# A change to a kernel

A Trainium2 kernel in raw Bass. Each change is traced through the code before it is run; then its result is given, and at the end why.

## The inputs

From the reference program:

~~~python
kernel_name = 'mk_seq_postln_d1_jaxref_r4_68da40'
~~~

The reference program's inputs, by name, type and shape:

~~~text
L0_attn_x: float32 [8, 2048, 256]
L0_attn_q_w: float32 [256, 256]
L0_attn_q_b: float32 [256]
L0_attn_k_w: float32 [256, 256]
L0_attn_k_b: float32 [256]
L0_attn_v_w: float32 [256, 256]
L0_attn_v_b: float32 [256]
L0_attn_conv_w: float32 [256, 1, 3]
L0_attn_conv_b: float32 [256]
L0_attn_out_w: float32 [256, 256]
L0_attn_out_b: float32 [256]
L0_ffn_ln_gamma: float32 [256]
L0_ffn_ln_beta: float32 [256]
L0_ffn_fc1_q: int32 [256, 1024]
L0_ffn_fc1_scales: float32 [2, 1024]
L0_ffn_fc1_bias: float32 [1024]
L0_ffn_fc2_q: int32 [1024, 256]
L0_ffn_fc2_scales: float32 [8, 256]
L0_ffn_fc2_bias: float32 [256]
~~~

## The kernel

This version passes the check below. Parts that the changes do not touch are left out, as marked.

~~~python
from contextlib import ExitStack
import concourse.bass as bass
from concourse import mybir
F32 = mybir.dt.float32
F32R = mybir.dt.float32r
I32 = mybir.dt.int32
ALU = mybir.AluOpType
ACT = mybir.ActivationFunctionType
AX = mybir.AxisListType
P = 128
B, N, C = 8, 2048, 256
H, D = 16, 16
NK = N // 2
F = 1024
QB = 512
NB = B * N // QB
BPB = N // QB
CC = C // P
FC = F // P
TT = QB // P
KB = QB // 2
KT = NK // P
G = 4
HG = H // G
KROWS = 3 * D
HALF = P // 2
VC = 2 * D
DEN = NB * H // P
STEPS = G * KT
LEAD = 12
EPS = 1e-5
# ... lines 32 to 35 left out
def build_layer(nc, x, wq_t, wk_t, wv_t, wo_t, w1_q, w2_q, cols, rows, out):
    x_blk = x.rearrange("(n t p) c -> n p t c", t=TT, p=P)
    out_blk = out.rearrange("(n t p) c -> n p t c", t=TT, p=P)
    scratch = lambda name, shape: nc.dram_tensor(name, shape, F32, kind="Internal").ap()
    q_hi_d, q_lo_d = scratch("q_hi_d", [NB, C, QB]), scratch("q_lo_d", [NB, C, QB])
    k_hi_d, k_lo_d = scratch("k_hi_d", [B, C, NK]), scratch("k_lo_d", [B, C, NK])
    v_d = scratch("v_d", [B, NK, H * VC])
    o_d = scratch("o_d", [NB, H, VC, QB])
    rden_d = scratch("rden_d", [NB, H, QB])
    all_dens = o_d.rearrange("n h c t -> (n h) c t")[:, D, :].rearrange("(k p) t -> k p t", p=P)
    all_rdens = rden_d.rearrange("n h t -> (n h) t").rearrange("(k p) t -> k p t", p=P)
    with ExitStack() as whole:
        keep = lambda name, shape, dt=F32: whole.enter_context(nc.sbuf_tensor(name, shape, dt))
        col = keep("col", [P, NCOLS])
        ident = keep("ident", [P, P])
        wo = keep("wo", [P, CC, C])
        w1_hi, w1_lo = keep("w1_hi", [P, CC, F], F32R), keep("w1_lo", [P, CC, F], F32R)
        w2_hi, w2_lo = keep("w2_hi", [P, FC, C], F32R), keep("w2_lo", [P, FC, C], F32R)
        b1, b1_half = keep("b1", [P, FC]), keep("b1_half", [P, FC])
        ob = keep("ob", [P, TT, C])
        b2_half = keep("b2_half", [P, TT, C])
# ... lines 57 to 71 stand in the diff
    ctx = ExitStack()
    sb = lambda name, shape, dt=F32: ctx.enter_context(nc.sbuf_tensor(name, shape, dt))
    ps = lambda name, shape: ctx.enter_context(nc.psum_tensor(name, shape, F32))
    sem = lambda name: ctx.enter_context(nc.semaphore(name))
    return ctx, sb, ps, sem
def load_q(sp, e, n, g):
    for h in range(2):
        for r, src in enumerate((e["q_hi_d"], e["q_hi_d"], e["q_lo_d"])):
            heads = src[n][g * HG * D:(g + 1) * HG * D, :].rearrange("(a h d) t -> h d a t", h=2, d=D)
            at = h * HALF + r * D
            sp.dma_start(e["q_s"][g][at:at + D, :, :].bitcast(F32), heads[h]).then_inc(e["q_loaded"][g], 16)
def load_kv(sp, e, b, g):
    for h in range(2):
        for r, src in enumerate((e["k_hi_d"], e["k_lo_d"], e["k_hi_d"])):
            heads = src[b][g * HG * D:(g + 1) * HG * D, :].rearrange("(a h d) t -> h d a t", h=2, d=D)
            at = h * HALF + r * D
# ... lines 88 to 93 stand in the diff
    ctx, sb, ps, sem = stage(nc)
    with ctx:
        row = sb("row", [1, S1_R])
        w1_int, w2_int = sb("w1_int", [P, CC, F], I32), sb("w2_int", [P, FC, C], I32)
        w1_s, w2_s = sb("w1_s", [P, CC, F]), sb("w2_s", [P, FC, C])
        w1_f, w2_f = sb("w1_f", [P, CC, F]), sb("w2_f", [P, FC, C])
# ... lines 100 to 102 left out
        ob_ps, b2_ps, b1_ps = ps("ob_ps", [P, C]), ps("b2_ps", [P, C]), ps("b1_ps", [P, FC])
        small_loaded, w1_loaded, w2_loaded, wo_loaded, wqkv_loaded = (
            sem(n) for n in ("small_loaded", "w1_loaded", "w2_loaded", "wo_loaded", "wqkv_loaded"))
        consts, masked, vb_up, bias_up, filled = (sem(n) for n in ("consts", "masked", "vb_up", "bias_up", "filled"))
        w1_up, w2_up, scaled, full_up, hi_up, b1_done = (
            sem(n) for n in ("w1_up", "w2_up", "w2_scaled", "full_up", "w_hi_up", "b1_done"))
# ... lines 109 to 111 left out
        block = ctx.enter_context(nc.Block())
        @block.sync
        def _(sp):
            by_row = lambda a: a.rearrange("(a p) n -> p a n", p=P)
            sp.dma_start(col[:, :], e["cols"]).then_inc(small_loaded, 16)
            sp.dma_start(w1_int[:, :, :], by_row(e["w1_q"])).then_inc(w1_loaded, 16)
            for c in range(CC):
                scales = e["rows"][:, S1_R + c * F:S1_R + (c + 1) * F]
                sp.dma_start(w1_s[:, c, :], scales.to_broadcast([P, F])).then_inc(w1_loaded, 16)
            sp.dma_start(row[:, :], e["rows"][:, 0:S1_R]).then_inc(small_loaded, 16)
            sp.dma_start(w2_int[:, :, :], by_row(e["w2_q"])).then_inc(w2_loaded, 16)
            for k in (0, FH):
                scales = e["rows"][:, S2_R + k * C:S2_R + (k + FH) * C]
                sp.dma_start(w2_s[:, k:k + FH, :].rearrange("p a n -> p (a n)"), scales.to_broadcast([P, FH * C]))\
                    .then_inc(w2_loaded, 16)
            sp.dma_start(wo[:, :, :], by_row(e["wo_t"])).then_inc(wo_loaded, 16)
            for name in ("wq", "wk", "wv"):
                sp.dma_start(e[name][:, :, :], by_row(e[name + "_t"])).then_inc(wqkv_loaded, 16)
            sp.wait_ge(wqkv_loaded, 3 * 16)
        @block.gpsimd
        def _(pool):
            pool.memset(ones[:, :], 1.0).then_inc(consts, 1)
            pool.memset(half[:, :], 0.5).then_inc(consts, 1)
            pool.memset(minus_half[:, :], -0.5).then_inc(consts, 1)
            pool.memset(ident[:, :], 0.0).then_inc(masked, 1)
            pool.wait_ge(masked, 1)
            pool.affine_select(out=ident[:, :], in_=ident[:, :], compare_op=ALU.not_equal, fill=1.0, base=0,
                               pattern=[[-1, P]], channel_multiplier=1).then_inc(masked, 1)
            pool.wait_ge(masked, 2)
            for g in range(G):
                for h in range(2):
                    pool.memset(e["k_s"][g][h * HALF + 2 * D:(h + 1) * HALF, :, :].bitcast(F32), 1.0)\
                        .then_inc(masked, 1)
            pool.wait_ge(masked, 2 + 2 * G)
            for i, (full, hi, lo) in enumerate(pieces):
                pool.wait_ge(hi_up, i + 1)
                pool.tensor_tensor(lo, full, hi.bitcast(F32), ALU.subtract)
        @block.scalar
        def _(act):
            act.wait_ge(w2_loaded, 3 * 16)
            for k in (0, FH):
                nc.scalar.activation(w2_s[:, k:k + FH, :], w2_s[:, k:k + FH, :], ACT.Copy, scale=0.25)\
                    .then_inc(scaled, 1)
        @block.tensor
        def _(pe):
            pe.wait_ge(consts, 3)
            pe.wait_ge(small_loaded, 2 * 16)
            pe.matmul(b2_ps[:, :], half[:, :], row[:, B2_R:B2_R + C], start=True, stop=True).then_inc(bias_up, 1)
            pe.wait_ge(w1_up, CC)
            for f in range(FC):
                for c in range(CC):
                    last = pe.matmul(b1_ps[:, f:f + 1], w1_f[:, c, f * P:(f + 1) * P], col[:, BE_C + c:BE_C + c + 1],
                                     start=c == 0, stop=c == CC - 1)
            last.then_inc(b1_done, 1)
            pe.wait_ge(vb_up, CC)
            pe.wait_ge(wo_loaded, 16)
            for c in range(CC):
                pe.matmul(ob_ps[:, :], vb_wide[:, c, :], wo[:, c, :], start=c == 0, stop=False)
            pe.matmul(ob_ps[:, :], ones[0:1, :], row[:, OB_R:OB_R + C], start=False, stop=True).then_inc(bias_up, 1)
        @block.vector
        def _(dve):
            dve.wait_ge(consts, 3)
            dve.wait_ge(small_loaded, 2 * 16)
            for c in range(CC):
                dve.tensor_scalar(vb_wide[:, c, :], ones[:, :], col[:, VB_C + c:VB_C + c + 1], None,
                                  ALU.mult).then_inc(vb_up, 1)
            dve.tensor_scalar(qb_scaled[:, :], col[:, QB_C:QB_C + CC], float(D) ** -0.5, None, ALU.mult)
            dve.wait_ge(w1_loaded, (1 + CC) * 16)
            for c in range(CC):
                dve.scalar_tensor_tensor(out=w1_f[:, c, :], in0=w1_int[:, c, :], scalar=-128.0, in1=w1_s[:, c, :],
                                         op0=ALU.add, op1=ALU.mult).then_inc(w1_up, 1)
            for c in range(CC):
                dve.wait_ge(w1_up, c + 1)
                dve.tensor_scalar(w1_g[:, c, :], w1_f[:, c, :], col[:, GA_C + c:GA_C + c + 1], None,
                                  ALU.mult).then_inc(full_up, 1)
            for c in range(CC):
                dve.wait_ge(full_up, c + 1)
                dve.tensor_copy(pieces[c][1], pieces[c][0]).then_inc(hi_up, 1)
            for i, k in enumerate((0, FH)):
                dve.wait_ge(scaled, i + 1)
                dve.scalar_tensor_tensor(out=w2_f[:, k:k + FH, :], in0=w2_int[:, k:k + FH, :], scalar=-128.0,
                                         in1=w2_s[:, k:k + FH, :], op0=ALU.add, op1=ALU.mult).then_inc(full_up, 1)
            for i in range(CC, CC + 2):
                dve.wait_ge(full_up, i + 1)
                dve.tensor_copy(pieces[i][1], pieces[i][0]).then_inc(hi_up, 1)
            dve.wait_ge(bias_up, 2)
            dve.tensor_copy(b2_half[:, :, :], b2_ps[:, :].unsqueeze(1).to_broadcast([P, TT, C]))
            dve.tensor_copy(ob[:, :, :], ob_ps[:, :].unsqueeze(1).to_broadcast([P, TT, C]))
            dve.wait_ge(b1_done, 1)
            dve.tensor_tensor(b1[:, :], b1_ps[:, :], col[:, B1_C:B1_C + FC], ALU.add).then_inc(filled, 1)
            dve.wait_ge(filled, 1)
            dve.tensor_scalar(b1_half[:, :], b1[:, :], 0.5, None, ALU.mult)
def project(nc, e):
    x_blk, col, ident, wq, wk, wv, qb_scaled = (
        e[k] for k in ("x_blk", "col", "ident", "wq", "wk", "wv", "qb_scaled"))
    q_hi_d, q_lo_d, k_hi_d, k_lo_d, v_d = (e[k] for k in ("q_hi_d", "q_lo_d", "k_hi_d", "k_lo_d", "v_d"))
    ctx, sb, ps, sem = stage(nc)
    with ctx:
        two = range(2)
        x_in = [sb(f"x_in{j}", [P, TT, C]) for j in range(BPB)]
# ... lines 212 to 232 left out
        block = ctx.enter_context(nc.Block())
# ... lines 234 to 244 left out
            def load(b, j):
                sp.dma_start(x_in[j][:, :, :], x_blk[BPB * b + j]).then_inc(x_loaded[j], 16)
# ... lines 247 to 284 left out
        def _(pe):
            def turn(b, j):
                m, i = BPB * b + j, j % 2
                pe.wait_ge(x_loaded[j % BPB], 16 * (b + j // BPB + 1))
                for c in range(CC):
                    pe.wait_ge(xt_up, CC * m + c + 1)
                    for t in range(TT):
                        last = pe.transpose(xt_ps[c][:, t * P:(t + 1) * P], x_in[j % BPB][:, t, c * P:(c + 1) * P],
                                            ident[:, :])
                    last.then_inc(turned, 1)
            def products(b, j):
                m, i = BPB * b + j, j % 2
                pe.wait_ge(xt_up, CC * m + 2 * CC)
                for h in range(CC):
                    pe.wait_ge(q_up, CC * m + h + 1)
                    for c in range(CC):
                        last = pe.matmul(q_ps[h][:, :], wq[:, c, h * P:(h + 1) * P], x_t[i][:, c, 1:QB + 1],
# ... lines 302 to 305 left out
                for h in range(CC):
                    for c in range(CC):
                        last = pe.matmul(k_ps[:, h, :], wk[:, c, h * P:(h + 1) * P], conv[i][:, c, :],
# ... lines 309 to 311 left out
                for t in range(KB // P):
                    for c in range(CC):
                        last = pe.matmul(v_ps[:, t, :], conv[i][:, c, t * P:(t + 1) * P], wv[:, c, :],
# ... lines 315 to 319 left out
        def _(act):
            def turned_out(b, j):
                m, i = BPB * b + j, j % 2
                act.wait_ge(q_mm, 1 + CC * m)
                act.wait_ge(edge_up, 1 + m)
                for c in range(CC):
                    act.wait_ge(turned, CC * m + c + 1)
                    nc.scalar.activation(x_t[i][:, c, 1:QB + 1], xt_ps[c][:, :], ACT.Copy).then_inc(xt_up, 1)
            def products_out(b, j):
                m, i = BPB * b + j, j % 2
                act.wait_ge(lo_up, 1 + 2 * m)
                for h in range(CC):
                    act.wait_ge(q_mm, 1 + CC * m + h + 1 + CC)
                    nc.scalar.activation(q_f[i][:, h, :], q_ps[h][:, :], ACT.Identity,
                                         bias=qb_scaled[:, h:h + 1], scale=float(D) ** -0.5).then_inc(q_up, 1)
                act.wait_ge(k_mm, m + 1)
                for h in range(CC):
                    nc.scalar.activation(k_f[i][:, h, :], k_ps[:, h, :], ACT.Identity,
                                         bias=col[:, KB_C + h:KB_C + h + 1]).then_inc(k_up, 1)
                act.wait_ge(stored[i], 1 + BPB * ST // 2 * b + ST * (j // 2))
                act.wait_ge(v_mm, 1 + m + 2)
                nc.scalar.activation(v_f[i][:, :, :, 0:D], v_ps[:, :, :].rearrange("p t (h d) -> p t h d", h=H),
                                     ACT.Copy).then_inc(v_up, 2)
            act.sem_inc(xt_up, CC)
            act.sem_inc(q_up, CC)
            act.wait_ge(ones_up, 2)
            turned_out(0, 0)
            each_block(act, turned_out, products_out)
        @block.vector
        def _(dve):
# ... lines 350 to 380 left out
        @block.gpsimd
        def _(pool):
            for i in two:
                pool.memset(v_f[i][:, :, :, :], 1.0).then_inc(ones_up, 1)
            with pool.Fori(0, B) as b:
                for j in range(BPB):
                    m, i = BPB * b + j, j % 2
                    pool.wait_ge(stored[i], 1 + BPB * ST // 2 * b + ST * (j // 2))
                    pool.wait_ge(hi_up, 2 * m + 1)
                    pool.tensor_tensor(q_lo[i][:, :, :], q_f[i][:, :, :], q_hi[i][:, :, :].bitcast(F32),
                                       ALU.subtract).then_inc(lo_up, 1)
                    pool.wait_ge(hi_up, 2 * m + 2)
                    pool.tensor_tensor(k_lo[i][:, :, :], k_f[i][:, :, :], k_hi[i][:, :, :].bitcast(F32),
                                       ALU.subtract).then_inc(lo_up, 1)
# ... lines 395 to 400 stand in the diff
        RING = 3
        probs = [sb(f"probs{i}", [P, HG, QB]) for i in two]
        half_max = [sb(f"half_max{i}", [P, 2, 2 * TT, 2]) for i in two]
# ... lines 404 to 410 stand in the diff
        m_loaded = [sem(f"m_loaded{g}") for g in groups]
        o_stored = [sem(f"o_stored{i}") for i in two]
        first_mm, first_used, maxed, turned, row_up = (
            sem(n) for n in ("first_mm", "first_used", "maxed", "max_turned", "row_up"))
        scored, exped, pv_done, o_up = (sem(n) for n in ("scored", "exped", "pv_done", "o_up"))
        den_loaded, rden_up, rden_stored = sem("early_den_loaded"), sem("early_rden_up"), sem("early_rden_stored")
# ... lines 417 to 422 stand in the diff
            return score_ps[(4 * s + u + (s - AFTER + KT) // KT) % RING]
        assert (4 * STEPS + G) % RING == 0
        block = ctx.enter_context(nc.Block())
        @block.sync
        def _(sp):
            def load_max(n, g):
                sp.wait_ge(row_up, 1 + G * n + g + 1)
                sp.wait_ge(begun, 1)
                for h in half_rows:
                    at = h * HALF + KROWS
                    row = q_s[g][at:at + 1, :, :].rearrange("p a (t q) -> p (a t) q", t=TT)
                    sp.dma_start(row.bitcast(F32), max_row[g % 2][h * 2 * TT:(h + 1) * 2 * TT, :].bitcast(F32))\
                        .then_inc(m_loaded[g], 16)
            def one_block(n, refill, next_kv):
                for g in groups:
                    if g + 1 < G:
                        load_max(n, g + 1)
                    elif refill:
                        load_max(n + 1, 0)
                    if refill:
                        if next_kv is None:
                            sp.wait_ge(scored, 4 * (STEPS * n + KT * (g + 1)))
                        else:
                            sp.wait_ge(pv_done, STEPS * n + KT * (g + 1) + 2)
                            sp.wait_ge(begun, 1)
                            load_kv(sp, e, next_kv, g)
# ... lines 449 to 460 stand in the diff
                load_q(sp, e, 0, g)
            load_max(0, 0)
            with sp.Fori(0, B - 1) as b:
                for j in range(BPB):
                    one_block(BPB * b + j, True, b + 1 if j == BPB - 1 else None)
            for j in range(BPB - 1):
                one_block(BPB * (B - 1) + j, True, None)
            for i in two:
# ... lines 469 to 478 stand in the diff
        @block.tensor
        def _(pe):
            def first(n, part, u):
                g, r = part // KT % G, part % KT
                n1 = n + part // STEPS
# ... lines 484 to 489 left out
                if h == 0:
                    pe.wait_ge(first_used, 2 * (STEPS * n + part) + keys + 1)
                at = slice(h * HALF, h * HALF + KROWS)
                done = pe.matmul(first_ps[keys][:, h, :], q_s[g][at, a, t * P:(t + 1) * P],
# ... lines 494 to 502 left out
            def score(n, s, u, more):
                n, s = (n + 1, 0) if s == STEPS else (n, s)
                g, t, a, h = s // KT, s % KT, u // 2, u % 2
                if t == 0 and u == 0:
                    pe.wait_ge(m_loaded[g], 1 + ML * (n + 1))
                behind_turn = t == AFTER
                if behind_turn and u == 2 and (more or s + KT - 2 < STEPS):
                    pe.wait_ge(row_up, 1 + G * n + g + 2)
                near = behind_turn and u < 2
                pe.wait_ge(exped, 4 * (STEPS * n + s) + u + 1 + near)
                at = slice(h * HALF, h * HALF + KROWS + 1)
                pe.matmul(bank(s, u)[:, :], k_s[g][at, a, t * P:(t + 1) * P],
                          q_s[g][at, a, :], start=True, stop=True).then_inc(scored, 1)
            def weigh(n, s):
                g, t = s // KT, s % KT
                if t == 0:
                    pe.wait_ge(o_up, 1 + G * n + g)
                pe.wait_ge(exped, 4 * (STEPS * n + s + 1) + RING)
                for h in range(HG):
# ... lines 522 to 527 stand in the diff
                    follow = more or s + 1 < STEPS
                    if follow:
                        score(n, s + 1, 0, more)
                        score(n, s + 1, 1, more)
                    if ahead:
                        first(n, s + LEAD, 0)
                        first(n, s + LEAD, 1)
                    if follow:
                        score(n, s + 1, 2, more)
                    if ahead:
                        first(n, s + LEAD, 2)
                        first(n, s + LEAD, 3)
                    if follow:
                        score(n, s + 1, 3, more)
# ... lines 542 to 547 stand in the diff
                for u in range(4):
                    first(0, part, u)
                if part - LEAD == TURN - KT:
                    turn_max(0, part - LEAD)
            for u in range(4):
                score(0, 0, u, True)
# ... lines 554 to 559 stand in the diff
                n, s = (n + 1, 0) if s == STEPS else (n, s)
                k = STEPS * n + s
                act.wait_ge(pv_done, k + 1)
                for u in range(HG):
                    act.wait_ge(scored, 4 * k + u + 1)
                    nc.scalar.activation(probs[s % 2][:, u, :], bank(s, u)[:, :], ACT.Exp).then_inc(exped, 1)
            def one_block(n, more):
                for s in range(STEPS):
                    if more or s + 1 < STEPS:
                        exps(n, s + 1)
                    if s % KT == KT - 1:
                        g = s // KT
                        act.wait_ge(o_stored[g % 2], 1 + OS * 2 * n + OS * (g // 2))
                        act.wait_ge(pv_done, STEPS * n + s + 1 + 2)
                        nc.scalar.activation(o_sb[g % 2][:, :], pv_ps[:, :], ACT.Copy).then_inc(o_up, 1)
            act.sem_inc(pv_done, 2)
            exps(0, 0)
# ... lines 577 to 582 stand in the diff
                g, r = part // KT % G, part % KT
                t, a = r // 2, r % 2
                for keys in half_rows:
                    dve.wait_ge(first_mm, 2 * (STEPS * n + part) + keys + 1)
                    dve.reduce_max(half_max[g % 2][:, :, a * TT + t, keys], first_ps[keys][:, :, :], AX.X)\
                        .then_inc(first_used, 1)
                if r == KT - 1:
                    dve.wait_ge(first_used, 2 * (STEPS * n + part + 1) + 2)
                    halves = half_max[g % 2][:, :, :, :].rearrange("p h c k -> p (h c) k")
                    dve.tensor_reduce(neg_max[g % 2][:, :], halves, AX.X, ALU.max, negate=True)\
                        .then_inc(maxed, 1)
            def rows(n, s):
                g = (s - TURN) // KT + 1
                n, g = (n + 1, 0) if g == G else (n, g)
                slot, full = (g - 2, n + 1) if g >= 2 else (g + 2, n)
# ... lines 598 to 603 stand in the diff
                        maxima(n, s + LEAD)
                    if s % KT == TURN and (more or s + KT < STEPS):
                        rows(n, s)
            for part in range(LEAD):
                maxima(0, part)
                if part - LEAD == TURN - KT:
                    rows(0, part - LEAD)
            with dve.Fori(0, NB - 1) as n:
                one_block(n, True)
# ... lines 613 to 665 stand in the diff
            def __init__(self, i, k):
                self.i, self.k, self.n = i, k, UNROLL * i + 2 + k
            def has(self, d):
                return not isinstance(self.i, int) or 0 <= self.n + d < NB
            def buf(self, d, count=2):
# ... lines 671 to 679 stand in the diff
            for n in range(2 + UNROLL * TURNS, LAST + 1):
# ... lines 681 to 714 stand in the diff
        def _(pe):
            def project_out(n, j):
                pe.wait_ge(attn_up, n + 1)
                pe.wait_ge(r1_up, 1 + 2 * n)
                for t in range(TT):
                    for c in range(CC):
                        last = pe.matmul(proj_ps[t // 2][:, t % 2, :], num[j][:, c, t * P:(t + 1) * P], wo[:, c, :],
                                         start=c == 0, stop=c == CC - 1)
                    if t % 2:
                        last.then_inc(proj_mm, 1)
            def turn_hidden(n):
                pe.wait_ge(hid_up, 1 + TT * n + TT)
                pe.wait_ge(hlo_up, 1 + CC * n)
                for c in range(CC):
                    for t in range(TT):
                        last = pe.transpose(ht_ps[c][:, t * P:(t + 1) * P], hid[:, t, c * P:(c + 1) * P], ident[:, :])
                    last.then_inc(ht_mm, 1)
            def fc1(n, f):
# ... lines 733 to 737 left out
                for i, (w, h, c) in enumerate(pairs):
                    last = pe.matmul(fc1_ps[f % 2][:, :], w[:, c, cut], h[:, c, :], start=i == 0,
                                     stop=i == len(pairs) - 1)
                last.then_inc(fc1_mm, 1)
            def fc2(n, j, part):
                if part == 0:
                    pe.wait_ge(alo_up, FC * n + FC + RING)
                    pe.wait_ge(r3_up, 1 + 2 * n)
                t, half = part // 2, part % 2
                cut = slice(t * P, (t + 1) * P)
                for f in range(half * FC // 2, (half + 1) * FC // 2):
                    for i, (a, w) in enumerate(((a_hi, w2_hi), (a_hi, w2_lo), (a_lo, w2_hi))):
                        last = pe.matmul(fc2_ps[t // 2][:, t % 2, :], a[j][:, f, cut], w[:, f, :],
                                         start=f == 0 and i == 0, stop=f == FC - 1 and i == 2)
                if part % 4 == 3:
                    last.then_inc(fc2_mm, 1)
            def body(r):
                n = r.n
                for f in range(FC):
                    if r.has(0):
                        fc1(n, f)
                    if f == 0 and r.has(1):
                        project_out(n + 1, r.buf(1))
                    if f == FC - 1 and r.has(1):
                        turn_hidden(n + 1)
                    if r.has(-1):
                        for part in {FC - 2: (), FC - 1: (FC - 2, FC - 1)}.get(f, (f,)):
                            fc2(n - 1, r.buf(-1), part)
            rounds(pe, body)
        @block.scalar
        def _(act):
            def hidden_hi(n):
                act.wait_ge(fc1_mm, 1 + FC * n)
                for c in range(CC):
                    act.wait_ge(ht_mm, 1 + CC * n + c + 1)
                    nc.scalar.activation(h_hi[:, c, :], ht_ps[c][:, :], ACT.Copy).then_inc(hhi_up, 1)
            def before_silu(n, f):
                act.wait_ge(act_up, FC * n + f + 1)
                act.wait_ge(fc1_mm, 1 + FC * n + f + 1)
                nc.scalar.activation(tanh[f % 2][:, :], fc1_ps[f % 2][:, :], ACT.Tanh,
                                     bias=b1_half[:, f:f + 1], scale=0.5).then_inc(pre_up, 1)
                nc.scalar.activation(y[f % 2][:, :], fc1_ps[f % 2][:, :], ACT.Identity,
                                     bias=b1[:, f:f + 1]).then_inc(pre_up, 1)
            def normalise(n, k, src, dst, up):
                act.wait_ge(shifted[k], n + 1)
                for t in range(TT):
                    nc.scalar.activation(dst[:, t, :], src[:, t, :], ACT.Identity, bias=shift[k][:, t:t + 1],
                                         scale=rstd[k][:, t:t + 1]).then_inc(up, 1)
            def body(r):
                n = r.n
                for f in range(FC):
                    if r.has(0):
                        before_silu(n, f)
                    if f == 2 and r.has(-2):
                        act.wait_ge(out_stored[r.buf(-2)], 1 + 16 * r.pair(-2))
                        normalise(n - 2, 2, r3, y_out[r.buf(-2)], y_up)
                    if f == 4 and r.has(1):
                        act.wait_ge(ht_mm, 1 + CC * n + CC)
                        normalise(n + 1, 1, x1, hid, hid_up)
                if r.has(1):
                    hidden_hi(n + 1)
            act.sem_inc(pre_up, 4)
            act.sem_inc(act_up, 2)
            rounds(act, body)
        @block.vector
        def _(dve):
            def statistics(n, k, src):
                for t in range(TT):
                    dve.bn_stats(stats[k][:, t, :], src[:, t, :]).then_inc(st[k], 1)
                dve.drain()
                for t in range(TT):
                    dve.bn_aggr(mv[k][:, t, :], stats[k][:, t, :]).then_inc(st[k], 1)
                dve.wait_ge(st[k], SN * n + 2 * TT)
                dve.tensor_scalar(var_e[k][:, :], mv[k][:, :, 1], EPS, None, ALU.add).then_inc(st[k], 1)
            def mean_shift(n, k):
                dve.wait_ge(pw[k], n + 1)
                dve.scalar_tensor_tensor(out=shift[k][:, :], in0=mv[k][:, :, 0], scalar=-1.0, in1=rstd[k][:, :],
                                         op0=ALU.mult, op1=ALU.mult).then_inc(shifted[k], 1)
            def normalise_1(n):
                dve.wait_ge(pw[0], n + 1)
                dve.wait_ge(hid_up, 1 + TT * n)
                for t in range(TT):
                    dve.tensor_scalar(x1[:, t, :], r1[:, t, :], mv[0][:, t, 0:1], rstd[0][:, t:t + 1],
                                      ALU.subtract, ALU.mult).then_inc(x1_up, 1)
# ... lines 822 to 848 left out
            def body(r):
# ... lines 850 to 862 left out
                if r.has(1):
                    dve.wait_ge(x1b_up, 1 + n + 1)
# ... lines 865 to 868 left out
                if r.has(1):
                    dve.wait_ge(x1_up, TT * n + 2 * TT)
                    statistics(n + 1, 1, x1)
# ... lines 872 to 874 left out
                tile(4)
                tile(5)
                tile(6)
                if r.has(1):
# ... lines 879 to 887 stand in the diff
                pool.wait_ge(st[k], SN * (n + 1))
                pool.tensor_tensor(rstd[k][:, :], var_e[k][:, :], minus_half[:, :], ALU.pow).then_inc(pw[k], 1)
            def lower(n, j, f):
                pool.wait_ge(ahi_up, FC * n + f + 1)
                pool.tensor_tensor(a_lo[j][:, f, :], act_f[f % RING][:, :], a_hi[j][:, f, :].bitcast(F32), ALU.subtract)\
                    .then_inc(alo_up, 1)
            def body(r):
                n = r.n
                tile = (lambda f: lower(n, r.buf(0), f)) if r.has(0) else (lambda f: None)
# ... lines 897 to 950 left out
~~~

## The check

Each version is built for the chip and then run in the instruction-level simulator with its race detector on. The run must end, and the outputs must be finite and agree with the reference within bounds. A version can fail by a data race, a semaphore race, a deadlock, NaN or inf, wrong values, a read of memory that it has not written, or a refusal by the build. The simulator fills memory that was never written with NaN and refuses most reads of bytes that still belong to an earlier tile. The race detector takes semaphore waits and drains, with what follows from them, as order. Queue order serves between TensorE's matmuls and transposes, except in the row-tile case below; on another engine it does not order a compute instruction's write after an earlier compute instruction's read, whatever the distance. It also counts as data races, when nothing orders them, two engines on one PSUM bank and 32-partition quadrant, reads included; two matmuls from different row tiles of one tiling mode into one bank and quadrant; and two Pool instructions in which different Q7 cores both read or both write the same 16 partitions, the cores being counted from each operand's start partition. A wait on an engine's compute instruction covers its earlier compute instructions. Most reads of SBUF or PSUM bytes last written under another tensor's name are refused, padding included.

## Change 1, to the kernel above

~~~diff
--- before.py
+++ after.py
@@ -57,15 +57,30 @@
         qb_scaled = keep("qb_scaled", [P, CC])
         minus_half = keep("minus_half", [P, TT])
         with ExitStack() as until_finish:
-            room = lambda name, shape, dt=F32: until_finish.enter_context(nc.sbuf_tensor(name, shape, dt))
-            wq, wk, wv = (room(n, [P, CC, C]) for n in ("wq", "wk", "wv"))
+            room = lambda name, shape, dt=F32: until_finish.enter_context(nc.sbuf_tensor(name, shape, dt, side="right"))
             q_s = [room(f"q_s{g}", [P, 2, QB], F32R) for g in range(G)]
             k_s = [room(f"k_s{g}", [P, 2, NK], F32R) for g in range(G)]
             v_s = [room(f"v_s{g}", [P, KT, HG, VC]) for g in range(G)]
             q_loaded = [until_finish.enter_context(nc.semaphore(f"q_loaded{g}")) for g in range(G)]
             kv_loaded = [until_finish.enter_context(nc.semaphore(f"kv_loaded{g}")) for g in range(G)]
-            setup(nc, locals())
-            project(nc, locals())
+            with ExitStack() as until_attention:
+                wq, wk, wv = (until_attention.enter_context(nc.sbuf_tensor(n, [P, CC, C], F32, side="right")) for n in ("wq", "wk", "wv"))
+                setup(nc, locals())
+                project(nc, locals())
+            two = range(2)
+            mark = lambda name: whole.enter_context(nc.semaphore(name))
+            x_res = [keep(f"x_res{i}", [P, TT, C]) for i in two]
+            num, rden = ([keep(f"{name}{i}", [P, CC, QB]) for i in two] for name in ("num", "rden"))
+            r1, x1, hid, x1_b2_0 = (keep(name, [P, TT, C]) for name in ("r1", "x1", "hid", "x1_b2_0"))
+            h_hi, h_lo = keep("h_hi", [P, CC, QB], F32R), keep("h_lo", [P, CC, QB], F32R)
+            shift, var_e, rstd = ([keep(f"{name}{i}", [P, TT]) for i in range(3)] for name in ("shift", "var_e", "rstd"))
+            stats = [keep(f"stats{i}", [P, TT, 6]) for i in range(3)]
+            mv = [keep(f"mv{i}", [P, TT, 2]) for i in range(3)]
+            in_loaded = [mark(f"in_loaded{i}") for i in two]
+            st, pw, shifted = ([mark(f"{name}{i}") for i in range(3)] for name in ("st", "pw", "shifted"))
+            attn_up, xob_up, proj_mm, r1_up = (mark(n) for n in ("attn_up", "xob_up", "proj_mm", "r1_up"))
+            x1_up, x1b_up, hid_up, ht_mm, hhi_up, hlo_up = (
+                mark(n) for n in ("x1_up", "x1b_up", "hid_up", "ht_mm", "hhi_up", "hlo_up"))
             attention(nc, locals())
         finish(nc, locals())
 def stage(nc):
@@ -88,6 +103,16 @@
             sp.dma_start(e["k_s"][g][at:at + D, :, :].bitcast(F32), heads[h]).then_inc(e["kv_loaded"][g], 16)
     vs = e["v_d"][b].rearrange("(t p) c -> p t c", p=P)[:, :, g * HG * VC:(g + 1) * HG * VC]
     sp.dma_start(e["v_s"][g][:, :, :, :].rearrange("p t h c -> p t (h c)"), vs).then_inc(e["kv_loaded"][g], 16)
+def load_rows(sp, e, n, j):
+    sp.dma_start(e["x_res"][j][:, :, :], e["x_blk"][n]).then_inc(e["in_loaded"][j], 16)
+    for c in range(CC):
+        heads = slice(c * P // D, (c + 1) * P // D)
+        sp.dma_start(e["num"][j][:, c, :], e["o_d"][n][heads, 0:D, :]).then_inc(e["in_loaded"][j], 16)
+def load_rden(sp, e, n, j):
+    for c in range(CC):
+        heads = slice(c * P // D, (c + 1) * P // D)
+        each_row = e["rden_d"][n][heads, :].unsqueeze(1).to_broadcast([P // D, D, QB])
+        sp.dma_start(e["rden"][j][:, c, :], each_row).then_inc(e["in_loaded"][j], 16)
 def setup(nc, e):
     col, ident, wo, b1, b1_half, ob, b2_half = (e[k] for k in ("col", "ident", "wo", "b1", "b1_half", "ob", "b2_half"))
     qb_scaled, minus_half = e["qb_scaled"], e["minus_half"]
@@ -395,6 +420,12 @@
 def attention(nc, e):
     o_d, all_dens, all_rdens, ident, q_s, k_s, v_s, q_loaded, kv_loaded = (
         e[k] for k in ("o_d", "all_dens", "all_rdens", "ident", "q_s", "k_s", "v_s", "q_loaded", "kv_loaded"))
+    x_res, num, rden, r1, x1, hid, h_hi, h_lo, shift, stats, mv, var_e, rstd, wo, ob, b2_half, minus_half = (
+        e[k] for k in ("x_res", "num", "rden", "r1", "x1", "hid", "h_hi", "h_lo", "shift", "stats", "mv", "var_e", "rstd",
+                       "wo", "ob", "b2_half", "minus_half"))
+    in_loaded, st, pw, shifted, attn_up, xob_up, proj_mm, r1_up, x1_up, x1b_up, hid_up, ht_mm, hhi_up, hlo_up = (
+        e[k] for k in ("in_loaded", "st", "pw", "shifted", "attn_up", "xob_up", "proj_mm", "r1_up", "x1_up", "x1b_up",
+                       "hid_up", "ht_mm", "hhi_up", "hlo_up"))
     ctx, sb, ps, sem = stage(nc)
     with ctx:
         two, groups = range(2), range(G)
@@ -404,7 +435,7 @@
         neg_max = [sb(f"neg_max{i}", [P, TT * HG]) for i in two]
         max_row = [sb(f"max_row{i}", [TT * HG, P], F32R) for i in two]
         o_sb = [sb(f"o_sb{i}", [P, QB]) for i in two]
-        dens, rdens = [sb(f"dens{k}", [P, QB]) for k in range(DEN - 1)], [sb(f"rdens{k}", [P, QB]) for k in range(DEN - 1)]
+        dens = [sb(f"dens{k}", [P, QB]) for k in range(DEN - 1)]
         score_ps = [ps(f"score_ps{i}", [P, QB]) for i in range(RING)]
         first_ps = [ps(f"first_ps{i}", [P, 2, NK // 2]) for i in two]
         pv_ps = ps("pv_ps", [P, QB])
@@ -417,6 +448,9 @@
         begun = sem("sp_begun2")
         QL, KVL, ML, OS = 6 * 16, 7 * 16, 2 * 16, 16
         half_rows = range(2)
+        LD = (1 + 2 * CC) * 16
+        ROWS_AT = STEPS - 5
+        FIRSTS = 2 * STEPS * NB
         TURN = (2 * KT - LEAD) % KT
         AFTER = TURN + 2
         def bank(s, u):
@@ -449,12 +483,18 @@
                             sp.wait_ge(kv_loaded[g], KVL * (next_kv + 1))
                         sp.wait_ge(begun, 1)
                         load_q(sp, e, n + 1, g)
+                    if not refill and g == G - 2:
+                        sp.wait_ge(rden_up, 1)
+                        sp.dma_start(all_rdens[0], dens[0][:, :]).then_inc(rden_stored, 16)
+                        sp.wait_ge(rden_stored, 16)
+                        for i in two:
+                            load_rden(sp, e, i, i)
                     sp.wait_ge(o_up, 1 + G * n + g + 1)
                     sp.wait_ge(begun, 1)
                     heads = o_d[n][g * HG:(g + 1) * HG, :, :].rearrange("h c t -> (h c) t")
                     sp.dma_start(heads, o_sb[g % 2][:, :]).then_inc(o_stored[g % 2], 16)
             sp.sem_inc(begun, 1)
-            for given in (*o_stored, *m_loaded, o_up, row_up):
+            for given in (*o_stored, *m_loaded, o_up, row_up, ht_mm, hlo_up, r1_up, x1b_up, hid_up):
                 sp.sem_inc(given, 1)
             for g in groups[1:]:
                 load_kv(sp, e, 0, g)
@@ -469,10 +509,12 @@
                 sp.wait_ge(o_stored[i], 1 + OS * (DEN - 1) * P // H * G // 2)
             for k in range(DEN - 1):
                 sp.dma_start(dens[k][:, :], all_dens[k]).then_inc(den_loaded, 16)
+            for i in two:
+                load_rows(sp, e, i, i)
             one_block(NB - 1, False, None)
             sp.wait_ge(rden_up, DEN - 1)
-            for k in range(DEN - 1):
-                sp.dma_start(all_rdens[k], rdens[k][:, :]).then_inc(rden_stored, 16)
+            for k in range(1, DEN - 1):
+                sp.dma_start(all_rdens[k], dens[k][:, :]).then_inc(rden_stored, 16)
             sp.wait_ge(rden_stored, 16 * (DEN - 1))
             for i in two:
                 sp.wait_ge(o_stored[i], 1 + OS * NB * G // 2)
@@ -522,6 +564,22 @@
                     last = pe.matmul(pv_ps[h * VC:(h + 1) * VC, :], v_s[g][:, t, h, :], probs[s % 2][:, h, :],
                                      start=t == 0, stop=t == KT - 1)
                 last.then_inc(pv_done, 1)
+            def first_rows(t):
+                if t == 0:
+                    pe.wait_ge(attn_up, 1)
+                    pe.wait_ge(first_used, FIRSTS + 1)
+                for c in range(CC):
+                    last = pe.matmul(first_ps[0][:, t // 2, t % 2 * C:(t % 2 + 1) * C], num[0][:, c, t * P:(t + 1) * P],
+                                     wo[:, c, :], start=c == 0, stop=c == CC - 1)
+                if t % 2:
+                    last.then_inc(proj_mm, 1)
+            def first_hidden():
+                pe.wait_ge(first_used, FIRSTS + 2)
+                pe.wait_ge(hid_up, 1 + TT)
+                for c in range(CC):
+                    for t in range(TT):
+                        last = pe.transpose(first_ps[1][:, c, t * P:(t + 1) * P], hid[:, t, c * P:(c + 1) * P], ident[:, :])
+                    last.then_inc(ht_mm, 1)
             def one_block(n, more):
                 for s in range(STEPS):
                     ahead = more or s + LEAD < STEPS
@@ -542,6 +600,8 @@
                     weigh(n, s)
                     if s % KT == TURN and (more or s + KT < STEPS):
                         turn_max(n, s)
+                    if not more and ROWS_AT <= s < ROWS_AT + TT:
+                        first_rows(s - ROWS_AT)
             pe.sem_inc(first_used, 2)
             pe.sem_inc(exped, RING)
             for part in range(LEAD):
@@ -554,6 +614,7 @@
             with pe.Fori(0, NB - 1) as n:
                 one_block(n, True)
             one_block(NB - 1, False)
+            first_hidden()
         @block.scalar
         def _(act):
             def exps(n, s):
@@ -577,6 +638,13 @@
             with act.Fori(0, NB - 1) as n:
                 one_block(n, True)
             one_block(NB - 1, False)
+            act.wait_ge(shifted[1], 1)
+            for t in range(TT):
+                nc.scalar.activation(hid[:, t, :], x1[:, t, :], ACT.Identity, bias=shift[1][:, t:t + 1],
+                                     scale=rstd[1][:, t:t + 1]).then_inc(hid_up, 1)
+            for c in range(CC):
+                act.wait_ge(ht_mm, 1 + c + 1)
+                nc.scalar.activation(h_hi[:, c, :], first_ps[1][:, c, :], ACT.Copy).then_inc(hhi_up, 1)
         @block.vector
         def _(dve):
             def maxima(n, part):
@@ -598,6 +666,14 @@
                 dve.wait_ge(m_loaded[slot], 1 + ML * full)
                 dve.wait_ge(turned, G * n + g + 1)
                 dve.tensor_copy(max_row[g % 2][:, :], bank(s + 1, 4)[0:TT * HG, 0:P]).then_inc(row_up, 1)
+            def first_statistics(k, src):
+                for t in range(TT):
+                    dve.bn_stats(stats[k][:, t, :], src[:, t, :]).then_inc(st[k], 1)
+                dve.drain()
+                for t in range(TT):
+                    dve.bn_aggr(mv[k][:, t, :], stats[k][:, t, :]).then_inc(st[k], 1)
+                dve.wait_ge(st[k], 2 * TT)
+                dve.tensor_scalar(var_e[k][:, :], mv[k][:, :, 1], EPS, None, ALU.add).then_inc(st[k], 1)
             def one_block(n, more):
                 for s in range(STEPS):
                     if more or s + LEAD < STEPS:
@@ -613,53 +689,74 @@
             one_block(NB - 1, False)
             dve.wait_ge(den_loaded, 16 * (DEN - 1))
             for k in range(DEN - 1):
-                dve.reciprocal(rdens[k][:, :], dens[k][:, :]).then_inc(rden_up, 1)
+                dve.reciprocal(dens[k][:, :], dens[k][:, :]).then_inc(rden_up, 1)
+            dve.wait_ge(xob_up, 1)
+            for a in two:
+                dve.wait_ge(proj_mm, a + 1)
+                dve.tensor_tensor(r1[:, 2 * a:2 * a + 2, :], first_ps[0][:, a, :].rearrange("p (t c) -> p t c", c=C),
+                                  x_res[0][:, 2 * a:2 * a + 2, :], ALU.add).then_inc(r1_up, 1)
+            dve.wait_ge(r1_up, 1 + 2)
+            first_statistics(0, r1)
+            dve.wait_ge(pw[0], 1)
+            for t in range(TT):
+                dve.tensor_scalar(x1[:, t, :], r1[:, t, :], mv[0][:, t, 0:1], rstd[0][:, t:t + 1],
+                                  ALU.subtract, ALU.mult).then_inc(x1_up, 1)
+            dve.wait_ge(x1_up, TT)
+            first_statistics(1, x1)
+            dve.wait_ge(pw[1], 1)
+            dve.scalar_tensor_tensor(out=shift[1][:, :], in0=mv[1][:, :, 0], scalar=-1.0, in1=rstd[1][:, :],
+                                     op0=ALU.mult, op1=ALU.mult).then_inc(shifted[1], 1)
+            for c in range(CC):
+                dve.wait_ge(hhi_up, c + 1)
+                dve.tensor_tensor(h_lo[:, c, :], first_ps[1][:, c, :], h_hi[:, c, :].bitcast(F32), ALU.subtract)\
+                    .then_inc(hlo_up, 1)
+        @block.gpsimd
+        def _(pool):
+            for j in two:
+                pool.wait_ge(in_loaded[j], LD)
+                pool.tensor_tensor(num[j][:, :, :], num[j][:, :, :], rden[j][:, :, :], ALU.mult).then_inc(attn_up, 1)
+                pool.tensor_tensor(x_res[j][:, :, :], x_res[j][:, :, :], ob[:, :, :], ALU.add).then_inc(xob_up, 1)
+            for k in two:
+                pool.wait_ge(st[k], 2 * TT + 1)
+                pool.tensor_tensor(rstd[k][:, :], var_e[k][:, :], minus_half[:, :], ALU.pow).then_inc(pw[k], 1)
+            pool.wait_ge(x1_up, TT)
+            pool.tensor_tensor(e["x1_b2_0"][:, :, :], x1[:, :, :], b2_half[:, :, :], ALU.add).then_inc(x1b_up, 1)
 def finish(nc, e):
     x_blk, out_blk, o_d, rden_d, all_dens, all_rdens, ident, wo = (
         e[k] for k in ("x_blk", "out_blk", "o_d", "rden_d", "all_dens", "all_rdens", "ident", "wo"))
     w1_hi, w1_lo, w2_hi, w2_lo, b1, b1_half, ob, b2_half, minus_half = (
         e[k] for k in ("w1_hi", "w1_lo", "w2_hi", "w2_lo", "b1", "b1_half", "ob", "b2_half", "minus_half"))
+    x_in, num, rden, r1, x1, hid, h_hi, h_lo, shift, stats, mv, var_e, rstd = (
+        e[k] for k in ("x_res", "num", "rden", "r1", "x1", "hid", "h_hi", "h_lo", "shift", "stats", "mv", "var_e", "rstd"))
+    in_loaded, st, pw, shifted, attn_up, xob_up, proj_mm, r1_up, x1_up, x1b_up, hid_up, ht_mm, hhi_up, hlo_up = (
+        e[k] for k in ("in_loaded", "st", "pw", "shifted", "attn_up", "xob_up", "proj_mm", "r1_up", "x1_up", "x1b_up",
+                       "hid_up", "ht_mm", "hhi_up", "hlo_up"))
     ctx, sb, ps, sem = stage(nc)
     with ctx:
         two = range(2)
         RING = 4
         UNROLL = 4
-        x_in = [sb(f"x_res{i}", [P, TT, C]) for i in two]
-        num = [sb(f"num{i}", [P, CC, QB]) for i in two]
-        rden = [sb(f"rden{i}", [P, CC, QB]) for i in two]
-        r1, x1, hid, r3 = (sb(name, [P, TT, C]) for name in ("r1", "x1", "hid", "r3"))
-        x1_b2 = [sb(f"x1_b2_{i}", [P, TT, C]) for i in range(UNROLL)]
-        h_hi, h_lo = sb("h_hi", [P, CC, QB], F32R), sb("h_lo", [P, CC, QB], F32R)
+        r3 = sb("r3", [P, TT, C])
+        x1_b2 = [e["x1_b2_0"]] + [sb(f"x1_b2_{i}", [P, TT, C]) for i in range(1, UNROLL)]
         tanh, y = [sb(f"tanh{i}", [P, QB]) for i in two], [sb(f"y{i}", [P, QB]) for i in two]
-        shift = [sb(f"shift{i}", [P, TT]) for i in range(3)]
         act_f = [sb(f"act_f{i}", [P, QB]) for i in range(RING)]
         a_hi = [sb(f"a_hi{i}", [P, FC, QB], F32R) for i in two]
         a_lo = [sb(f"a_lo{i}", [P, FC, QB], F32R) for i in two]
         y_out = [sb(f"y_out{i}", [P, TT, C]) for i in two]
-        dens, rdens = sb("last_dens", [P, QB]), sb("last_rdens", [P, QB])
-        stats = [sb(f"stats{i}", [P, TT, 6]) for i in range(3)]
-        mv = [sb(f"mv{i}", [P, TT, 2]) for i in range(3)]
-        var_e = [sb(f"var_e{i}", [P, TT]) for i in range(3)]
-        rstd = [sb(f"rstd{i}", [P, TT]) for i in range(3)]
+        dens = sb("last_dens", [P, QB])
         proj_ps = [ps(f"proj_ps{i}", [P, 2, C]) for i in two]
-        shifted = [sem(f"shifted{i}") for i in range(3)]
         ht_ps = [ps(f"ht_ps{c}", [P, QB]) for c in range(CC)]
         fc1_ps = [ps(f"fc1_ps{i}", [P, QB]) for i in two]
         fc2_ps = [ps(f"fc2_ps{i}", [P, 2, C]) for i in two]
         den_loaded, rden_stored = sem("den_loaded"), sem("rden_stored")
-        in_loaded = [sem(f"in_loaded{i}") for i in two]
         out_stored = [sem(f"out_stored{i}") for i in two]
-        rden_up, attn_up, xob_up, proj_mm, r1_up = (sem(n) for n in ("rden_up", "attn_up", "xob_up", "proj_mm", "r1_up"))
-        st = [sem(f"st{i}") for i in range(3)]
-        pw = [sem(f"pw{i}") for i in range(3)]
-        x1_up, x1b_up, hid_up, ht_mm, hhi_up, hlo_up = (
-            sem(n) for n in ("x1_up", "x1b_up", "hid_up", "ht_mm", "hhi_up", "hlo_up"))
+        rden_up = sem("rden_up")
         fc1_mm, pre_up, act_up, ahi_up, alo_up, fc2_mm, r3_up, y_up = (
             sem(n) for n in ("fc1_mm", "pre_up", "act_up", "ahi_up", "alo_up", "fc2_mm", "r3_up", "y_up"))
         sp_begun = sem("sp_begun3")
         LD = (1 + 2 * CC) * 16
         SN = 2 * TT + 1
-        FIRST, LAST = -2, NB + 1
+        LAST = NB + 1
         TURNS = (NB - 4) // UNROLL
         block = ctx.enter_context(nc.Block())
         class Round:
@@ -671,9 +768,10 @@
                 return (2 + self.k + d) % count
             def pair(self, d):
                 return 2 * self.i + (2 + self.k + d) // 2
-        def rounds(eng, body):
-            for n in range(FIRST, 2):
+        def rounds(eng, body, behind_two=lambda: None):
+            for n in range(2):
                 body(Round(0, n - 2))
+            behind_two()
             with eng.Fori(0, TURNS) as i:
                 for k in range(UNROLL):
                     body(Round(i, k))
@@ -681,34 +779,27 @@
                 body(Round(TURNS, n - 2 - UNROLL * TURNS))
         @block.sync
         def _(sp):
-            def load(n, j):
-                sp.dma_start(x_in[j][:, :, :], x_blk[n]).then_inc(in_loaded[j], 16)
-                for c in range(CC):
-                    heads = slice(c * P // D, (c + 1) * P // D)
-                    sp.dma_start(num[j][:, c, :], o_d[n][heads, 0:D, :]).then_inc(in_loaded[j], 16)
-                    each_row = rden_d[n][heads, :].unsqueeze(1).to_broadcast([P // D, D, QB])
-                    sp.dma_start(rden[j][:, c, :], each_row).then_inc(in_loaded[j], 16)
             def body(r):
                 n = r.n
                 if r.has(0) and r.has(2):
                     sp.wait_ge(r1_up, 2 * n + 3)
                     sp.wait_ge(sp_begun, 1)
-                    load(n + 2, r.buf(2))
+                    load_rows(sp, e, n + 2, r.buf(2))
+                    load_rden(sp, e, n + 2, r.buf(2))
                 if r.has(-2):
                     sp.wait_ge(y_up, 1 + TT * n - TT)
                     sp.wait_ge(sp_begun, 1)
                     sp.dma_start(out_blk[n - 2], y_out[r.buf(-2)][:, :, :]).then_inc(out_stored[r.buf(-2)], 16)
             sp.sem_inc(sp_begun, 1)
-            for given in (fc1_mm, ht_mm, *out_stored, hlo_up, r1_up, r3_up, x1b_up, y_up, hid_up):
+            for given in (fc1_mm, *out_stored, r3_up, y_up):
                 sp.sem_inc(given, 1)
             sp.sem_inc(fc2_mm, 3)
-            for j in two:
-                load(j, j)
             sp.dma_start(dens[:, :], all_dens[DEN - 1]).then_inc(den_loaded, 16)
-            sp.wait_ge(rden_up, 1)
-            sp.dma_start(all_rdens[DEN - 1], rdens[:, :]).then_inc(rden_stored, 16)
-            sp.wait_ge(rden_stored, 16)
-            rounds(sp, body)
+            def last_rden():
+                sp.wait_ge(rden_up, 1)
+                sp.dma_start(all_rdens[DEN - 1], dens[:, :]).then_inc(rden_stored, 16)
+                sp.wait_ge(rden_stored, 16)
+            rounds(sp, body, last_rden)
             for j in two:
                 sp.wait_ge(out_stored[j], 1 + 16 * NB // 2)
         @block.tensor
@@ -879,9 +970,10 @@
                     hidden_lo(n + 1)
                 tile(7)
             dve.sem_inc(alo_up, RING)
-            dve.wait_ge(den_loaded, 16)
-            dve.reciprocal(rdens[:, :], dens[:, :]).then_inc(rden_up, 1)
-            rounds(dve, body)
+            def last_rden():
+                dve.wait_ge(den_loaded, 16)
+                dve.reciprocal(dens[:, :], dens[:, :]).then_inc(rden_up, 1)
+            rounds(dve, body, last_rden)
         @block.gpsimd
         def _(pool):
             def root(n, k):
~~~

### Trace

1. Hunks in order.
- build_layer: q_s, k_s, v_s and wq/wk/wv go to the right side. wq/wk/wv are freed after `project`. x_res, num, rden, r1, x1, hid, x1_b2_0, h_hi/h_lo, the statistics tiles and 21 semaphores become long-lived.
- load_rows and load_rden: finish's `load` split in two.
- attention unpacking; rdens dropped in favour of in-place dens; LD = 80, ROWS_AT = 27, FIRSTS = 2048.
- sync: early store of rden chunk 0, row loads, more `given` increments.
- tensor: first_rows into first_ps[0], first_hidden into first_ps[1].
- scalar, vector, gpsimd: block 0's first half of finish.
- finish: takes over those tiles and semaphores; rounds start at n = 0; last_rden moves behind two rounds.

2. Space. Per partition, kept before: wo 2, w1 16, w2 16, ob and b2_half 8, ident 0.5, small rest: about 44 KiB. New kept tiles: 8 + 16 + 16 + 8 and under 1, so about 49. In attention the right side holds 16 + 32 + 16 = 64, and the stage probs 16, o_sb 4, dens 6, small rest 2. Total about 185 KiB against about 208. In finish the right side is gone; r3 4, x1_b2 12, tanh/y 8, act_f 8, a_hi/a_lo 64, y_out 8, dens 2 give 106, total about 199 KiB. The same tiles lived there before with one more 2 KiB tile. first_ps takes 4 banks, score 3, pv 1; none is added.

3. Do the row loads read finished DRAM? `load_rows(sp, e, i, i)` follows waits for both o_stored at 1 + 16·3·128//16·4//2 = 769, i.e. 48 stores each, blocks 0 to 23. Stores sharing a semaphore are serialised, because scalar waits on o_stored before refilling o_sb. Blocks 0 and 1 are therefore in o_d. Each j gets 3·16 here and 2·16 from load_rden, 80 in all, and Pool's `pool.wait_ge(in_loaded[j], LD)` asks for exactly 80.

4. Is rden ready when broadcast? At g = 2 of block 31: `sp.wait_ge(rden_up, 1)`, store all_rdens[0] from dens[0], wait 16, then load_rden. Chunk 0 is rows 0 to 127, which is blocks 0 to 7. Vector raises rden_up only after its whole last one_block and den_loaded 48, so the in-place reciprocal reads landed data. The final loop stores k = 1, 2 and waits for 48, which counts the early store too.

5. Can sync at g = 2 be in a cycle? TURN = (16 - 12) % 8 = 4. Vector's last work in block 31 is rows at s = 20, which needs m_loaded[1] (issued by sync at g = 0) and turn_max on TensorE at s = 20. Sync issues load_max(31, 3) before the rden wait, so scores of g = 3 have their maxima. The o store of g = 2 is delayed, yet the last scalar copy (g = 3) waits for o_stored[1], the g = 1 store, already issued. TensorE at s = 27 waits attn_up ≥ 1, which hangs on Pool, in_loaded, sync at g = 2 and vector after s = 20. None needs TensorE past s = 27. No cycle.

6. first_ps reuse. first_used starts at 2 and gains 2 per part over 1024 parts, ending at 2050. The last keys = 0 reduction brings 2049 = FIRSTS + 1, the last keys = 1 brings 2050 = FIRSTS + 2. The waits therefore cover both final reads, and no `first` follows, since the last is issued at s = 19.
In first_rows, t = 0, 1 write bank 0 of first_ps[0] and t = 2, 3 bank 1. proj_mm rises at t = 1 and 3; vector reads bank a at proj_mm ≥ a + 1, so it never shares a bank with a write. The PSUM page of the Trainium skill says a starting matmul clears the whole bank's bits but keeps data; t = 0's two-step group has ended before t = 1 starts, so its sum stands.
Operands are [128,128] and [128,256], output 256 columns: legal.

7. Vector chain. r1 takes one PSUM and one SBUF input of shape [128,2,256], after xob_up and proj_mm. `dve.wait_ge(r1_up, 1 + 2)` needs the given 1 plus both adds. bn_stats, drain, bn_aggr, wait st ≥ 8, then var_e brings st to 9. Pool waits 2·4 + 1 = 9 and writes rstd; vector waits pw[0]. x1 is waited with x1_up 4 before the second statistics. shift[1] follows pw[1], and st[1] ≥ 8 was waited for mv[1]. Every same-engine read after write has a wait or drain.

8. Scalar and first_hidden. shifted[1] comes after x1 and pw[1], so hid's inputs x1, shift and rstd are covered. hid_up reaches 5; TensorE waits 1 + 4. Transposes for c go to bank c of first_ps[1]; scalar copies bank c at ht_mm ≥ c + 2, while TensorE may write only bank c + 1. Vector's h_lo reads bank c after hhi_up ≥ c + 1, when scalar has left it.
Could ht_mm's given 1 arrive late, so that transposes meet the wait alone? Sync gives it at the start, before the loads on which Pool, first_rows and hid depend; it is ordered earlier.

9. Pool. num and x_res are changed in place in distinct tiles, all starting at partition 0, with no PSUM operand. x1_b2_0 reads x1 after x1_up ≥ 4. It is block 0's slot, as (2 + k + d) % 4 for n = 0 gives 0. The finish code that formed it is left out, so the formula x1 + b2_half cannot be compared. w2 times 0.25 and b2 times 0.5 against unscaled x1 fit a half-weighted branch.

10. Counts carried into finish. Block 0 leaves attn_up 2, xob_up 2 (blocks 0 and 1), proj_mm 2, r1_up 3, st 9, pw 1, x1_up 4, x1b_up 2, hid_up 5, ht_mm 3, hhi_up 2, hlo_up 3, shifted[1] 1. The former rounds -2 and -1, whose printed conditions allow only has(1) and has(2) work, would leave the same. Round 0 checks: project_out(1) needs attn_up 2 and r1_up 3; turn_hidden(1) needs hlo_up 3; normalise_1(1) needs hid_up 5; x1b_up 2; hid(1) needs ht_mm 3. All agree. The givens removed from finish (ht_mm, hlo_up, r1_up, x1b_up, hid_up) are those added in attention; fc1_mm, out_stored, r3_up, y_up and fc2_mm remain.

11. Sync in finish. At n = 0 it waits r1_up 3 and refills buffer 0 with block 2; at n = 1 it waits 5, met by vector's round 0. Then last_rden waits for vector, which reaches it after round 1. Round 1 needs block 2's rows, already issued, and Pool's block 3 rows come from sync's n = 1. In the loop n = 2 loads block 4 onward, while chunk 3 serves blocks 24 to 31, so the late store precedes its readers. Lines 897 to 950 of Pool are left out; no printed line contradicts this.

12. Weighing. No fault was found on the printed lines. The riskiest new access is the projection into first_ps[0] during attention, closed by `pe.wait_ge(first_used, FIRSTS + 1)`. The remaining doubt is the unseen Pool and vector code of finish and the right-side allocation. The forecast is a pass.

Verdict before the run: it passes the check (chance of passing: 87 in 100).

### Result

The version failed with a semaphore race.

~~~text
SemaphoreRace: PE (I-6061) increments semaphore 190:fc1_mm from 2 to 3 and is not ordered after Activation (I-7582)'s wait for it >= 2, which can be met by SP (I-5806) (incremented it to 1) and also by this update: on hardware the wait may pass after either.
~~~

## Trying a fix

The message concerns fc1_mm: scalar's wait for at least 2 is before_silu(0, 0), 1 + 0 + 0 + 1. It counts sync's given 1 and TensorE's fc1(0, 0). TensorE's update from 2 to 3 is fc1(0, 1), ordered neither after that wait nor after sync's given: had the given come late, fc1(0, 0) and fc1(0, 1) alone would make 2. Before, project_out(0) waited through attn_up for loads that sync issued after all its givens. Starting at `for n in range(2):`, with block 0's loads in attention, removed that order. The 3 given to fc2_mm may be exposed likewise. A repair can order TensorE behind all of sync's finish givens. Raising sp_begun last and waiting for it on TensorE does so for both counters.

~~~diff
--- before.py
+++ after.py
@@ -791,8 +791,8 @@
                     sp.wait_ge(sp_begun, 1)
                     sp.dma_start(out_blk[n - 2], y_out[r.buf(-2)][:, :, :]).then_inc(out_stored[r.buf(-2)], 16)
-            sp.sem_inc(sp_begun, 1)
             for given in (fc1_mm, *out_stored, r3_up, y_up):
                 sp.sem_inc(given, 1)
             sp.sem_inc(fc2_mm, 3)
+            sp.sem_inc(sp_begun, 1)
             sp.dma_start(dens[:, :], all_dens[DEN - 1]).then_inc(den_loaded, 16)
             def last_rden():
@@ -855,4 +855,5 @@
                         for part in {FC - 2: (), FC - 1: (FC - 2, FC - 1)}.get(f, (f,)):
                             fc2(n - 1, r.buf(-1), part)
+            pe.wait_ge(sp_begun, 1)
             rounds(pe, body)
         @block.scalar
~~~

Every fc1_mm and fc2_mm update of TensorE now follows sync's givens, so a later update is ordered after the increments that scalar's or vector's wait counted. sp_begun has one increment, and sync waits for nothing before it, so no deadlock or new count arises. No space is used. The r3_up and y_up updates likely follow TensorE's products. The remaining risk is a second fault in left-out finish lines or in the new attention work; a pass is likely. Chance of passing: 80 in 100.

The patched version passed the check.

The run confirms that TensorE's wait for `sp_begun` ends the race; the patched version was not run on a chip. The patch cures the fault by real order, and gives up TensorE's freedom to start `fc1` before all of sync's credits. Crediting `fc1_mm` and `fc2_mm` on TensorE's own queue is another place. That `project_out(0)` waited through `attn_up` for those loads, and that `fc2_mm` was exposed, were guesses at left-out lines, and no run tested `fc2_mm` alone.

## Why change 1 failed

The rule is the message's: a wait must not be meetable by different sets of increments. An increment that the wait did not count is safe when it comes after the wait, or after the increments that the wait counted. Before change 1 the warm-up rounds from `FIRST` = -2 stood ahead of any `fc1`, and likely hung on `load(j, j)`, which SP issued after its credits.

On a chip a late credit only makes the wait ask for one more tile. The TensorE page of the Trainium skill says matmuls complete in program order, so tile 0 is done either way. For this pair only the checker objects.

The trace in hindsight. Step 10 fell short at a line that is true in itself: "fc1_mm, out_stored, r3_up, y_up and fc2_mm remain." It matched totals and took an unchanged credit as still safe. It never asked what orders SP's credit before PE's increments once rounds -2 and -1 are gone.

Step 8 asked exactly that of `ht_mm` ("Could ht_mm's given 1 arrive late") and closed it by the loads. The same question for `fc1_mm` had no closing line until the patched version gave TensorE a wait for `sp_begun`. Step 11 followed SP's waits, loads and stores in finish but not its credits. The counts in steps 2 to 7 recount correctly, and the run of the patched version showed no second fault.

To carry over. When a change drops warm-up rounds or moves loads, take each semaphore credited by one engine and raised by another, and find the chain that orders the producer's later increments after the credit and whatever else the wait counted, or after the wait itself; equal totals do not supply it.
